# A change to a kernel

A Trainium2 kernel in raw Bass. Each change is traced through the code before it is run; then its result is given, and at the end why.

## The inputs

The reference program's inputs, by name, type and shape:

~~~text
x: float32 [32, 128, 128]
cond_1024: float32 [32, 128]
fside_Bx1x1024x16_0: float32 [32, 1, 128, 16]
itok_B_14_1018: int32 [32]
L0_cond_W_f: float32 [128, 128]
L0_cond_b_f: float32 [128]
L0_cond_W_i: float32 [128, 128]
L0_cond_b_i: float32 [128]
L0_cond_W_h: float32 [128, 128]
L0_cond_b_h: float32 [128]
L1_cond_W_router: float32 [8, 256]
L1_cond_router_bias: float32 [8]
L1_cond_s_w1: float32 [2, 256, 128]
L1_cond_s_w3: float32 [2, 256, 128]
L1_cond_s_w2: float32 [2, 128, 256]
L1_cond_r_w1: float32 [8, 128, 128]
L1_cond_r_w2: float32 [8, 128, 128]
L2_cond_W: float32 [128, 128]
L2_cond_fc_bias: float32 [128]
~~~

## The kernel

This version passes the check below. Parts that the changes do not touch are left out, as marked.

~~~python
import concourse.bass as bass
from concourse import mybir
from contextlib import ExitStack
B, S, D = 32, 128, 128
R = 16
E = 8
SHARED = 2
GB = 4
N = GB * S
GROUPS = B // GB
PAD = S + 1
EPS = 1e-8
KEEP = 0.8
BIG = 3.0e38
SU = SHARED * 2
WF, WI, WH = 0, 1, 2
W1, W3 = 3, 3 + SU
WR = 3 + 2 * SU
WL = WR + E
BLOCKS = WL + 1
class Step:
    def __init__(self, start, register=None, step=2):
        self.start, self.register, self.step = start, register, step
    def plus(self, n):
        return Step(self.start + n, self.register, self.step)
    @property
    def runs(self):
        return self.register is not None or 0 <= self.start < GROUPS
    @property
    def first(self):
        return self.register is None and self.start == 0
    @property
    def parity(self):
        return self.start % 2
    def count(self, per_group, k):
        if self.register is None:
            return self.start * per_group + k
        return self.register * (self.step * per_group) + (self.start * per_group + k)
def build(nc, xT, condT, fsT, fsR, itok, wfT, bf, wiT, bi, whT, bh, wrT, rbias, s1T, s3T, s2T, r1T, r2T, wlT, fcb,
          c_block, c_sel, c_eye, c_index, c_rank, outT):
    F32, F32R, I32 = mybir.dt.float32, mybir.dt.float32r, mybir.dt.int32
    ALU, ACT, AX = mybir.AluOpType, mybir.ActivationFunctionType, mybir.AxisListType
    with ExitStack() as ctx:
        def sb(name, shape, dt=F32):
            return ctx.enter_context(nc.sbuf_tensor(name, shape, dt))
        def sem(name):
            return ctx.enter_context(nc.semaphore(name))
        w_raw = sb("w_raw", [128, BLOCKS, 128])
        w_hi = sb("w_hi", [128, BLOCKS, 128], F32R)
        w_lo = sb("w_lo", [128, BLOCKS, 128], F32R)
        down = sb("down", [128, SU + E, 128])
        wr_raw = sb("wr_raw", [128, 2, E])
        wr_hi = sb("wr_hi", [128, E], F32R)
        wr_lo = sb("wr_lo", [128, E], F32R)
        cond = sb("cond", [128, B])
        biases = sb("biases", [128, 4])
        route_bias = sb("route_bias", [128, E])
        rank = sb("rank", [128, E])
        index = sb("index", [128, 2])
        block_mask = sb("block_mask", [128, N])
        sel_raw = sb("sel_raw", [128, E, 128])
        sel = sb("sel", [128, E, 128], F32R)
        eye_raw = sb("eye_raw", [128, 128])
        eye = sb("eye", [128, 128], F32R)
        eps_col = sb("eps_col", [128, 1])
        ones = sb("ones", [128, 128])
        scan_mask = sb("scan_mask", [128, GB * PAD])
        tok_i = sb("tok_i", [128, B], I32)
        tok_f = sb("tok_f", [128, B])
        keep = sb("keep", [128, B])
# ... lines 71 to 74 left out
        bias2 = sb("bias2", [128, B])
# ... lines 76 to 124 left out
        bank = [ctx.enter_context(nc.psum_tensor(f"bank{i}", [128, N], F32)) for i in range(8)]
        ACC, ROUTE, LOWRANK, LINEAR = bank[5], bank[6], bank[7], bank[4]
        GATE = (bank[3], bank[7])
        PAIRS = ((bank[3], bank[4]), (bank[7], bank[5]), (bank[0], bank[1]), (bank[2], bank[3]))
        w0_loaded, wup_loaded, down_loaded = sem("w0_loaded"), sem("wup_loaded"), sem("down_loaded")
        small_loaded, consts_loaded = sem("small_loaded"), sem("consts_loaded")
        x_loaded, x_res_loaded = sem("x_loaded"), sem("x_res_loaded")
        v_loaded, u_loaded, out_stored = sem("v_loaded"), sem("u_loaded"), sem("out_stored")
        w0_split, wup_split, consts_ready = sem("w0_split"), sem("wup_split"), sem("consts_ready")
        pads_ready, keep_ready, kept_counted = sem("pads_ready"), sem("keep_ready"), sem("kept_counted")
        setup_step, cond_routed, route_cond_ready = sem("setup_step"), sem("cond_routed"), sem("route_cond_ready")
# ... lines 136 to 146 left out
        shared_mm, silu_ready, h_shared_ready = sem("shared_mm"), sem("silu_ready"), sem("h_shared_ready")
        expert_mm, gate_mm, gelu_ready = sem("expert_mm"), sem("gate_mm"), sem("gelu_ready")
        h_gated_ready, down_mm = sem("h_gated_ready"), sem("down_mm")
        x2_ready, x2_hi_ready, x2_lo_ready = sem("x2_ready"), sem("x2_hi_ready"), sem("x2_lo_ready")
        v_hi_ready, v_lo_ready = sem("v_hi_ready"), sem("v_lo_ready")
        z1_mm, z1_ready, linear_mm, act2_ready = sem("z1_mm"), sem("z1_ready"), sem("linear_mm"), sem("act2_ready")
        x3_ready, out_ready = sem("x3_ready"), sem("out_ready")
        block = ctx.enter_context(nc.Block())
        GATE_STEPS = 24
        SETUP_STEPS = 11
        SMALL = 10
        TURNS = (GROUPS - 4) // 2
        def columns(g, width):
            return bass.ds(g.count(width, 0), width)
        def column(g, per_group, j):
            return bass.ds(g.count(per_group, j), 1)
        @block.sync
        def _(sp):
            def step(g):
                if g.plus(3).runs:
                    sp.wait_ge(x_lo_ready, g.plus(2).count(1, 1))
                    sp.dma_start(x_in[:], xT[:, columns(g.plus(3), N)]).then_inc(x_loaded, 16)
                if g.plus(2).runs:
                    sp.wait_ge(x1_ready, g.plus(1).count(1, 1))
                    sp.dma_start(x_res[:], xT[:, columns(g.plus(2), N)]).then_inc(x_res_loaded, 16)
                if not g.first:
                    sp.wait_ge(out_ready, g.count(1, 0))
                    sp.dma_start(v_in[:], fsT[:, columns(g, GB * R)]).then_inc(v_loaded, 16)
                    for half in range(2):
                        sp.dma_start(u_in[64 * half:64 * half + 64, :],
                                     fsR[columns(g, GB * R), :]).then_inc(u_loaded, 16)
                    sp.dma_start(outT[:, columns(g.plus(-1), N)], out_sb[:]).then_inc(out_stored, 16)
            sp.dma_start(x_in[:], xT[:, 0:N]).then_inc(x_loaded, 16)
            for n, w in enumerate((wfT, wiT, whT)):
                sp.dma_start(w_raw[:, n, :], w).then_inc(w0_loaded, 16)
            sp.dma_start(x_res[:], xT[:, 0:N]).then_inc(x_res_loaded, 16)
            sp.dma_start(w_raw[:, W1:W3, :], s1T).then_inc(wup_loaded, 16)
            sp.dma_start(w_raw[:, W3:WR, :], s3T).then_inc(wup_loaded, 16)
            sp.dma_start(w_raw[:, WR:WL, :], r1T).then_inc(wup_loaded, 16)
            sp.dma_start(w_raw[:, WL, :], wlT).then_inc(wup_loaded, 16)
            sp.dma_start(v_in[:], fsT[:, 0:GB * R]).then_inc(v_loaded, 16)
            for half in range(2):
                sp.dma_start(u_in[64 * half:64 * half + 64, :], fsR[0:GB * R, :]).then_inc(u_loaded, 16)
            sp.dma_start(down[:, 0:SU, :], s2T).then_inc(down_loaded, 16)
            sp.dma_start(down[:, SU:SU + E, :], r2T).then_inc(down_loaded, 16)
            sp.wait_ge(x_lo_ready, 1)
            sp.dma_start(x_in[:], xT[:, N:2 * N]).then_inc(x_loaded, 16)
            sp.wait_ge(x1_ready, 1)
            sp.dma_start(x_res[:], xT[:, N:2 * N]).then_inc(x_res_loaded, 16)
            sp.wait_ge(x_lo_ready, 2)
            sp.dma_start(x_in[:], xT[:, 2 * N:3 * N]).then_inc(x_loaded, 16)
            step(Step(0))
            with sp.Fori(0, TURNS) as turn:
                step(Step(1, turn))
                step(Step(2, turn))
            step(Step(GROUPS - 3))
            step(Step(GROUPS - 2))
            step(Step(GROUPS - 1))
            sp.wait_ge(out_ready, GROUPS)
            sp.dma_start(outT[:, (GROUPS - 1) * N:GROUPS * N], out_sb[:]).then_inc(out_stored, 16)
            sp.wait_ge(out_stored, 16 * (GROUPS + 1))
        @block.scalar
        def _(act):
            act.dma_start(biases[:, 0:1], bf).then_inc(small_loaded, 16)
            act.dma_start(biases[:, 1:2], bi).then_inc(small_loaded, 16)
            act.dma_start(biases[:, 2:3], bh).then_inc(small_loaded, 16)
            act.dma_start(cond[:], condT).then_inc(small_loaded, 16)
            act.dma_start(wr_raw[:], wrT).then_inc(small_loaded, 16)
            act.dma_start(route_bias[:], rbias.partition_broadcast(128)).then_inc(small_loaded, 16)
            act.dma_start(biases[:, 3:4], fcb).then_inc(small_loaded, 16)
            act.dma_start(tok_i[:], itok.partition_broadcast(128)).then_inc(small_loaded, 16)
            act.dma_start(index[:], c_index).then_inc(small_loaded, 16)
            act.dma_start(rank[:], c_rank).then_inc(small_loaded, 16)
            act.dma_start(eye_raw[:], c_eye).then_inc(consts_loaded, 16)
            act.dma_start(sel_raw[:], c_sel).then_inc(consts_loaded, 16)
            act.dma_start(block_mask[:], c_block).then_inc(consts_loaded, 16)
            def gates(g):
                if g.first:
                    act.wait_ge(small_loaded, 16 * SMALL)
                act.wait_ge(gates_mm, g.count(3, 1))
                nc.scalar.activation(forget[:], bank[0][:], ACT.Sigmoid, bias=biases[:, 0:1]).then_inc(forget_ready, 1)
                act.wait_ge(gates_mm, g.count(3, 2))
                if not g.first:
                    act.wait_ge(input_norm_ready, g.count(1, 0))
                nc.scalar.activation(inp[:], bank[1][:], ACT.Sigmoid, bias=biases[:, 1:2]).then_inc(inp_ready, 1)
                act.wait_ge(gates_mm, g.count(3, 3))
                if not g.first:
                    act.wait_ge(new_info_ready, g.count(1, 0))
                nc.scalar.activation(cand[:], bank[2][:], ACT.Identity, bias=biases[:, 2:3]).then_inc(cand_ready, 1)
            def logs(g, before):
                nc.scalar.preload_act_table_set("natural_log_exp_and_others")
                if g.runs:
                    act.wait_ge(gate_sum_ready, g.count(1, 1))
                    nc.scalar.activation(log_sum[:], gate_sum[:], ACT.Ln).then_inc(log_sum_ready, 1)
                    act.wait_ge(log_sum_ready, g.count(1, 1))
                    nc.scalar.activation(inv_sum[:], log_sum[:], ACT.Exp, scale=-1.0).then_inc(inv_sum_ready, 1)
                if before.runs:
                    act.wait_ge(log_scale_ready, before.count(1, 1))
                    nc.scalar.activation(scaling[:], log_scale[:], ACT.Exp).then_inc(scaling_ready, 1)
                    nc.scalar.activation(retained[:].rearrange("p (b s) -> p b s", b=GB),
                                         log_cum[:].rearrange("p (b s) -> p b s", b=GB)[:, :, 1:PAD],
                                         ACT.Exp).then_inc(retained_ready, 1)
                if g.runs:
                    act.wait_ge(forget_norm_ready, g.count(1, 1))
                    if g.first:
                        act.wait_ge(pads_ready, 4)
                    nc.scalar.activation(log_ret[:].rearrange("p (b s) -> p b s", b=GB)[:, :, 1:PAD],
                                         forget_norm[:].rearrange("p (b s) -> p b s", b=GB),
                                         ACT.Ln, bias=eps_col[:, 0:1]).then_inc(log_ret_ready, 1)
            def scores(g):
                nc.scalar.preload_act_table_set("sigmoid_and_others")
                act.wait_ge(logits_ready, g.count(1, 1))
                nc.scalar.activation(score[:], logits[:], ACT.Sigmoid).then_inc(score_ready, 1)
            def shared(g):
                nc.scalar.preload_act_table_set("silu_and_others")
                for s in range(SU):
                    act.wait_ge(shared_mm, g.count(SU, s + 1))
                    if s >= 2 or not g.first:
                        act.wait_ge(h_shared_ready, g.count(SU, s - 1))
                    nc.scalar.activation(silu[s % 2][:], PAIRS[s][0][:], ACT.Silu).then_inc(silu_ready, 1)
            def experts(g, prev):
                for e in range(E):
                    if e == 3:
                        linear(prev)
                    act.wait_ge(expert_mm, g.count(E, e + 1))
                    if e >= 3:
                        act.wait_ge(h_gated_ready, g.count(E, e - 2))
                    elif e == 0 and not g.first:
                        act.wait_ge(h_gated_ready, g.count(E, 0))
                    nc.scalar.activation(gelu[e % 3][:], bank[e % 3][:], ACT.Gelu).then_inc(gelu_ready, 1)
            def linear(g):
                if g.runs:
                    if g.first:
                        act.wait_ge(setup_step, SETUP_STEPS)
                    act.wait_ge(linear_mm, g.count(1, 1))
                    if not g.first:
                        act.wait_ge(x3_ready, g.count(1, 0))
                    for j in range(GB):
                        last = nc.scalar.activation(act2[:, j * S:(j + 1) * S], LINEAR[:, j * S:(j + 1) * S], ACT.Gelu,
                                                    bias=bias2[:, column(g, GB, j)])
                    last.then_inc(act2_ready, 1)
            def step(g):
                scores(g)
                if g.plus(2).runs:
                    gates(g.plus(2))
                shared(g)
                if g.plus(1).runs:
                    logs(g.plus(2), g.plus(1))
                nc.scalar.preload_act_table_set("gelu_and_others")
                experts(g, g.plus(-1))
            nc.scalar.preload_act_table_set("sigmoid_and_others")
            gates(Step(0))
            logs(Step(0), Step(-1))
            logs(Step(-1), Step(0))
            nc.scalar.preload_act_table_set("sigmoid_and_others")
            gates(Step(1))
            logs(Step(1), Step(-1))
# ... lines 304 to 312 left out
        def _(pool):
            nc.gpsimd.memset(ones[:], 1.0).then_inc(consts_ready, 1)
            nc.gpsimd.memset(out_sb[:], 0.0).then_inc(out_stored, 16)
            def split_x(g):
                pool.wait_ge(x_hi_ready, g.count(1, 1))
                nc.gpsimd.tensor_tensor(x_lo[:], x_in[:], x_hi[:].bitcast(F32), ALU.subtract)\
                    .then_inc(x_lo_ready, 1)
            def input_norms(g):
                pool.wait_ge(inv_sum_ready, g.count(1, 1))
                pool.wait_ge(inp_ready, g.count(1, 1))
                nc.gpsimd.tensor_tensor(input_norm[:], inp[:], inv_sum[:], ALU.mult).then_inc(input_norm_ready, 1)
            def new_infos(g):
                pool.wait_ge(input_norm_ready, g.count(1, 1))
                pool.wait_ge(cand_ready, g.count(1, 1))
                if not g.first:
                    pool.wait_ge(scaled_ready, g.count(1, 0))
                nc.gpsimd.tensor_tensor(new_info[:], input_norm[:], cand[:], ALU.mult).then_inc(new_info_ready, 1)
            def scale(g):
                pool.wait_ge(scaling_ready, g.count(1, 1))
                pool.wait_ge(new_info_ready, g.count(1, 1))
                if g.first:
                    pool.wait_ge(pads_ready, 4)
                nc.gpsimd.tensor_tensor(scaled[:].rearrange("p (b s) -> p b s", b=GB)[:, :, 1:PAD],
                                        scaling[:].rearrange("p (b s) -> p b s", b=GB),
                                        new_info[:].rearrange("p (b s) -> p b s", b=GB), ALU.mult)\
                    .then_inc(scaled_ready, 1)
            def residual1(g):
                pool.wait_ge(hidden_ready, g.count(1, 1))
                pool.wait_ge(x_res_loaded, g.count(16, 16))
                nc.gpsimd.tensor_tensor(x1[g.parity][:], hidden[:], x_res[:], ALU.add).then_inc(x1_ready, 1)
                pool.wait_ge(x1_hi_ready, g.count(1, 1))
                nc.gpsimd.tensor_tensor(x1_lo[g.parity][:], x1[g.parity][:], x1_hi[g.parity][:].bitcast(F32),
                                        ALU.subtract).then_inc(x1_lo_ready, 1)
            def output(g):
                if g.runs:
                    pool.wait_ge(act2_ready, g.count(1, 1))
                    pool.wait_ge(x2_ready, g.count(1, 1))
                    nc.gpsimd.tensor_tensor(x3[:], x2[:], act2[:], ALU.add).then_inc(x3_ready, 1)
                    pool.wait_ge(x3_ready, g.count(1, 1))
                    pool.wait_ge(out_stored, g.count(16, 16))
                    if g.first:
                        pool.wait_ge(setup_step, SETUP_STEPS)
                    nc.gpsimd.tensor_tensor(out_sb[:].rearrange("p (b s) -> p b s", b=GB),
                                            x3[:].rearrange("p (b s) -> p b s", b=GB),
                                            gain[:, columns(g, GB)].unsqueeze(2).to_broadcast([128, GB, S]),
                                            ALU.mult).then_inc(out_ready, 1)
            def step(g):
                nxt, after_next = g.plus(1), g.plus(2)
                if after_next.runs:
                    input_norms(after_next)
                if nxt.runs:
                    scale(nxt)
                if after_next.runs:
                    new_infos(after_next)
                if nxt.runs:
                    residual1(nxt)
                if g.plus(3).runs:
                    split_x(g.plus(3))
                if not g.first:
                    output(g.plus(-1))
            split_x(Step(0))
            input_norms(Step(0))
            new_infos(Step(0))
            scale(Step(0))
            split_x(Step(1))
            residual1(Step(0))
            input_norms(Step(1))
            new_infos(Step(1))
            split_x(Step(2))
            step(Step(0))
            with pool.Fori(0, TURNS) as turn:
                step(Step(1, turn))
                step(Step(2, turn))
            step(Step(GROUPS - 3))
            step(Step(GROUPS - 2))
# ... lines 388 to 390 left out
        def _(dve):
            def split_x(g):
                dve.wait_ge(x_loaded, g.count(16, 16))
                if not g.first:
                    dve.wait_ge(gates_mm, g.plus(-1).count(3, 3))
                nc.vector.tensor_copy(x_hi[:], x_in[:]).then_inc(x_hi_ready, 1)
            def seq(t):
                return t[:].rearrange("p (b s) -> p b s", b=GB)
            def gate_total(g):
                dve.wait_ge(forget_ready, g.count(1, 1))
                dve.wait_ge(inp_ready, g.count(1, 1))
                nc.vector.scalar_tensor_tensor(gate_sum[:], forget[:], EPS, inp[:], ALU.add, ALU.add)\
                    .then_inc(gate_sum_ready, 1)
            def normalize(g):
                dve.wait_ge(inv_sum_ready, g.count(1, 1))
                nc.vector.tensor_tensor(forget_norm[:], forget[:], inv_sum[:], ALU.mult).then_inc(forget_norm_ready, 1)
            def retention(g):
                dve.wait_ge(log_ret_ready, g.count(1, 1))
                if g.first:
                    dve.wait_ge(pads_ready, 4)
                if not g.first:
                    dve.wait_ge(retained_ready, g.count(1, 0))
                nc.vector.tensor_tensor_scan(log_cum[:], scan_mask[:], log_ret[:], 0.0, ALU.mult, ALU.add)\
                    .then_inc(log_cum_ready, 1)
                dve.wait_ge(log_cum_ready, g.count(1, 1))
                nc.vector.tensor_tensor(seq(log_scale), seq(log_cum)[:, :, S:PAD].to_broadcast([128, GB, S]),
                                        seq(log_cum)[:, :, 0:S], ALU.subtract).then_inc(log_scale_ready, 1)
            def recurrence(g):
                dve.wait_ge(scaled_ready, g.count(1, 1))
                nc.vector.tensor_tensor_scan(scaled_cum[:], scan_mask[:], scaled[:], 0.0, ALU.mult, ALU.add)\
                    .then_inc(scaled_cum_ready, 1)
                dve.wait_ge(scaled_cum_ready, g.count(1, 1))
                dve.wait_ge(retained_ready, g.count(1, 1))
                if not g.first:
                    dve.wait_ge(x1_ready, g.count(1, 0))
                for j in range(GB):
                    last = nc.vector.scalar_tensor_tensor(
                        hidden[:, j * S:(j + 1) * S], retained[:, j * S:(j + 1) * S], cond[:, column(g, GB, j)],
                        scaled_cum[:, j * PAD + 1:(j + 1) * PAD], ALU.mult, ALU.add)
                last.then_inc(hidden_ready, 1)
            def split_x1(g):
                dve.wait_ge(x1_ready, g.count(1, 1))
                nc.vector.tensor_copy(x1_hi[g.parity][:], x1[g.parity][:]).then_inc(x1_hi_ready, 1)
            def route_logits(g):
                dve.wait_ge(route_mm, g.count(1, 1))
                if g.first:
                    dve.wait_ge(route_cond_ready, 1)
                nc.vector.tensor_tensor(logits[:], ROUTE[:, 0:GB * E], route_cond[:, columns(g, GB * E)], ALU.add)\
                    .then_inc(logits_ready, 1)
            tt = nc.vector.tensor_tensor
            sc = score[:].rearrange("p (b e) -> p b e", b=GB)
            def wide(t):
                return t[:].unsqueeze(2).to_broadcast([128, GB, E])
            def per_expert(t):
                return t[:].unsqueeze(1).to_broadcast([128, GB, E])
            def gate_link(g, done):
                def link(ins, wait=True):
                    nonlocal done
                    ins.then_inc(gate_step, 1)
                    if wait:
                        dve.wait_ge(gate_step, g.count(GATE_STEPS, done))
                    done += 1
                return link
# ... lines 454 to 466 left out
            def choose_second(g):
                link = gate_link(g, 7)
                link(nc.vector.scalar_tensor_tensor(t8["rest"][:], t8["one1"][:], -BIG, t8["biased"][:],
                                                    ALU.mult, ALU.add))
                choose(g, link, "2", "rest")
            def gates_of_chosen(g):
# ... lines 473 to 475 left out
                link(nc.vector.tensor_reduce(t1["denom"][:], t8["kept"][:], AX.X, ALU.add))
                link(nc.vector.tensor_scalar(t1["denom_eps"][:], t1["denom"][:], 1e-9, None, ALU.add), wait=False)
                link(nc.vector.tensor_scalar(t1["valid"][:], t1["denom"][:], 1e-9, None, ALU.is_gt))
                link(nc.vector.reciprocal(t1["inv_denom"][:], t1["denom_eps"][:]), wait=False)
                link(nc.vector.tensor_scalar(t1["fallback"][:], t1["valid"][:], -0.5, 0.5, ALU.mult, ALU.add))
                link(tt(t1["gain_valid"][:], t1["inv_denom"][:], t1["valid"][:], ALU.mult), wait=False)
                link(tt(t8["even"][:], t8["chosen"][:], wide(t1["fallback"]), ALU.mult))
                link(tt(t8["gate_a"][:], t8["kept"][:], wide(t1["gain_valid"]), ALU.mult))
# ... lines 484 to 487 left out
            def gates_out(g):
                dve.wait_ge(gates_T_mm, g.count(1, 1))
                if not g.first:
                    dve.wait_ge(gate_mm, g.plus(-1).count(E, E))
                nc.vector.tensor_copy(gates_T[:], ROUTE[:]).then_inc(gates_T_ready, 1)
            def shared(g, s):
                dve.wait_ge(silu_ready, g.count(SU, s + 1))
                if s == 0 and not g.first:
                    dve.wait_ge(down_mm, g.plus(-1).count(E, E))
                nc.vector.scalar_tensor_tensor(h_shared[:, s, :], silu[s % 2][:], 1.0 / SHARED,
                                               PAIRS[s][1][:], ALU.mult, ALU.mult)\
                    .then_inc(h_shared_ready, 1)
            def expert(g, e):
                dve.wait_ge(gelu_ready, g.count(E, e + 1))
# ... lines 502 to 506 left out
            def residual2(g):
                dve.wait_ge(down_mm, g.count(E, E))
                if not g.first:
                    dve.wait_ge(x3_ready, g.count(1, 0))
                nc.vector.scalar_tensor_tensor(x2[:], ACC[:], 1.0 / 4, x1[g.parity][:], ALU.mult, ALU.add)\
                    .then_inc(x2_ready, 1)
                dve.wait_ge(x2_ready, g.count(1, 1))
                nc.vector.tensor_copy(x2_hi[:], x2[:]).then_inc(x2_hi_ready, 1)
                dve.wait_ge(x2_hi_ready, g.count(1, 1))
                nc.vector.tensor_tensor(x2_lo[:], x2[:], x2_hi[:].bitcast(F32), ALU.subtract).then_inc(x2_lo_ready, 1)
            def split_v(g):
                dve.wait_ge(v_loaded, g.count(16, 16))
# ... lines 519 to 524 left out
            def mask_z1(g):
                if g.runs:
                    dve.wait_ge(z1_mm, g.count(1, 1))
                    nc.vector.tensor_tensor(z1[:], block_mask[:], LOWRANK[:], ALU.mult).then_inc(z1_ready, 1)
            setup = [0]
            def link(ins):
                setup[0] += 1
                ins.then_inc(setup_step, 1)
                dve.wait_ge(setup_step, setup[0])
            nc.vector.memset(eps_col[:], EPS).then_inc(pads_ready, 1)
            nc.vector.memset(log_ret[:], 0.0).then_inc(pads_ready, 1)
            nc.vector.memset(scaled[:], 0.0).then_inc(pads_ready, 1)
            link(nc.vector.memset(scan_mask[:], 1.0))
            nc.vector.memset(seq(scan_mask)[:, :, 0:1], 0.0).then_inc(pads_ready, 1)
            dve.wait_ge(w0_loaded, 48)
            nc.vector.tensor_copy(w_hi[:, 0:W1, :], w_raw[:, 0:W1, :]).then_inc(w0_split, 1)
            split_x(Step(0))
            dve.wait_ge(w0_split, 1)
            nc.vector.tensor_tensor(w_lo[:, 0:W1, :], w_raw[:, 0:W1, :], w_hi[:, 0:W1, :].bitcast(F32), ALU.subtract)\
                .then_inc(w0_split, 1)
            dve.wait_ge(small_loaded, 16 * SMALL)
            nc.vector.tensor_scalar(keep[:], cond[:], KEEP, None, ALU.is_lt).then_inc(keep_ready, 1)
            link(nc.vector.tensor_copy(tok_f[:], tok_i[:]))
            link(nc.vector.tensor_scalar(hit_a[:], tok_f[:], index[:, 0:1], None, ALU.is_equal))
            link(nc.vector.tensor_scalar(hit_b[:], tok_f[:], index[:, 1:2], None, ALU.is_equal))
            link(nc.vector.tensor_tensor(hit_a[:], hit_a[:], hit_b[:], ALU.add))
            link(nc.vector.tensor_scalar(bias2[:], cond[:], biases[:, 3:4], None, ALU.add))
            link(nc.vector.tensor_copy(wr_hi[:], wr_raw[:, 0, :]))
            link(nc.vector.tensor_tensor(wr_lo[:], wr_raw[:, 0, :], wr_hi[:].bitcast(F32), ALU.subtract))
            gate_total(Step(0))
            normalize(Step(0))
            retention(Step(0))
            dve.wait_ge(wup_loaded, 64)
            for a, b in ((W1, WR), (WR, BLOCKS)):
                nc.vector.tensor_copy(w_hi[:, a:b, :], w_raw[:, a:b, :]).then_inc(wup_split, 1)
                dve.wait_ge(wup_split, 1 if a == W1 else 3)
                nc.vector.tensor_tensor(w_lo[:, a:b, :], w_raw[:, a:b, :], w_hi[:, a:b, :].bitcast(F32), ALU.subtract)\
                    .then_inc(wup_split, 1)
                if a == W1:
                    recurrence(Step(0))
                    split_x(Step(1))
                    split_x1(Step(0))
            dve.wait_ge(kept_counted, 1)
            link(nc.vector.tensor_scalar(all_zero[:], bank[6][:, 0:B], 0.0, None, ALU.is_equal))
            link(nc.vector.tensor_tensor(hit_b[:], all_zero[:], hit_a[:], ALU.mult))
            dve.wait_ge(cond_routed, 1)
            nc.vector.tensor_copy(route_cond[:], bank[7][:, 0:B * E]).then_inc(route_cond_ready, 1)
            nc.vector.tensor_tensor(gain[:], hit_b[:], keep[:], ALU.max).then_inc(keep_ready, 1)
            dve.wait_ge(keep_ready, 2)
            dve.wait_ge(route_cond_ready, 1)
            link(nc.vector.tensor_scalar(gain[:], gain[:], 1.0, None, ALU.add))
            assert setup[0] == SETUP_STEPS
            dve.wait_ge(consts_loaded, 48)
            dve.wait_ge(consts_ready, 1)
            nc.vector.tensor_copy(eye[:], eye_raw[:]).then_inc(consts_ready, 1)
            nc.vector.tensor_copy(sel[:], sel_raw[:]).then_inc(consts_ready, 1)
            nc.vector.memset(gate_parts[:].bitcast(F32), 0.0).then_inc(consts_ready, 1)
            dve.wait_ge(consts_ready, 4)
            gate_total(Step(1))
            normalize(Step(1))
            retention(Step(1))
            split_x(Step(2))
            route_logits(Step(0))
            def step(g):
                nxt, after_next, prev = g.plus(1), g.plus(2), g.plus(-1)
                choose_first(g)
                if not g.first:
                    split_v(prev)
                if after_next.runs:
                    gate_total(after_next)
                choose_second(g)
                shared(g, 0)
                shared(g, 1)
                shared(g, 2)
                shared(g, 3)
                gates_of_chosen(g)
                if after_next.runs:
                    normalize(after_next)
                if not g.first:
                    mask_z1(prev)
                gates_out(g)
                if after_next.runs:
                    retention(after_next)
                for e in range(E):
                    expert(g, e)
                    if e == 1 and nxt.runs:
                        recurrence(nxt)
                    if e == 3 and nxt.runs:
                        split_x1(nxt)
                    if e == 4 and g.plus(3).runs:
                        split_x(g.plus(3))
                if nxt.runs:
                    route_logits(nxt)
                residual2(g)
# ... lines 619 to 628 left out
        def _(pe):
            def split_product(out, w, hi, lo, start=True, stop=True):
                nc.tensor.matmul(out, w_hi[:, w, :], hi, start=start, stop=False)
                nc.tensor.matmul(out, w_lo[:, w, :], hi, start=False, stop=False)
                return nc.tensor.matmul(out, w_hi[:, w, :], lo, start=False, stop=stop)
            def gates(g):
                if g.first:
                    pe.wait_ge(w0_split, 2)
                elif g.start <= 2:
                    pe.wait_ge(cand_ready, g.start)
                else:
                    pe.wait_ge(gelu_ready, g.plus(-3).count(E, E))
                pe.wait_ge(x_hi_ready, g.count(1, 1))
                pe.wait_ge(x_lo_ready, g.count(1, 1))
                for n in (WF, WI, WH):
                    split_product(bank[n][:], n, x_hi[:], x_lo[:]).then_inc(gates_mm, 1)
            def route(g):
                pe.wait_ge(x1_hi_ready, g.count(1, 1))
                pe.wait_ge(x1_lo_ready, g.count(1, 1))
                if g.first:
                    pe.wait_ge(route_cond_ready, 1)
                else:
                    pe.wait_ge(gates_T_ready, g.count(1, 0))
                for j in range(GB):
                    out = ROUTE[:, j * E:(j + 1) * E]
                    hi, lo = (t[g.parity][:, j * S:(j + 1) * S] for t in (x1_hi, x1_lo))
                    nc.tensor.matmul(out, hi, wr_hi[:], start=True, stop=False)
                    nc.tensor.matmul(out, hi, wr_lo[:], start=False, stop=False)
                    last = nc.tensor.matmul(out, lo, wr_hi[:], start=False, stop=True)
                last.then_inc(route_mm, 1)
            def shared(g):
                if g.first:
                    pe.wait_ge(wup_split, 4)
                for s in range(SU):
                    if s == 0 and not g.first:
                        pe.wait_ge(h_gated_ready, g.count(E, 0))
                    elif s == 1 and not g.first:
                        pe.wait_ge(x2_ready, g.count(1, 0))
                    elif s == 2:
                        if g.plus(2).runs:
# ... lines 669 to 671 left out
                    elif s == 3:
                        pe.wait_ge(silu_ready, g.count(SU, 1))
                    hi, lo = x1_hi[g.parity][:], x1_lo[g.parity][:]
                    split_product(PAIRS[s][0][:], W1 + s, hi, lo)
                    split_product(PAIRS[s][1][:], W3 + s, hi, lo).then_inc(shared_mm, 1)
            def transpose_gates(g):
                pe.wait_ge(gate_parts_ready, g.count(1, 1))
                if g.first:
                    pe.wait_ge(consts_ready, 4)
                for j in range(GB):
                    last = nc.tensor.matmul(ROUTE[:, j * S:(j + 1) * S], gate_parts[:, j, :], eye[:],
                                            start=True, stop=True)
                last.then_inc(gates_T_mm, 1)
            def low_rank(g):
                if g.runs:
                    pe.wait_ge(x2_lo_ready, g.count(1, 1))
                    pe.wait_ge(v_lo_ready, g.count(1, 1))
                    if g.plus(1).runs:
                        pe.wait_ge(silu_ready, g.plus(1).count(SU, 2))
                    v = v_parts[:].rearrange("p h k -> p (h k)")
                    nc.tensor.matmul(LOWRANK[:], v, x2_hi[:], start=True, stop=False)
                    nc.tensor.matmul(LOWRANK[:], v, x2_lo[:], start=False, stop=True).then_inc(z1_mm, 1)
            def linear(g):
                if g.runs:
                    if g.plus(1).runs:
                        pe.wait_ge(h_shared_ready, g.plus(1).count(SU, 1))
                    split_product(LINEAR[:], WL, x2_hi[:], x2_lo[:], stop=False)
                    pe.wait_ge(z1_ready, g.count(1, 1))
                    pe.wait_ge(u_loaded, g.count(32, 32))
                    nc.tensor.matmul(LINEAR[:], u_in[:], z1[:], start=False, stop=True).then_inc(linear_mm, 1)
            def up(g, e):
                if e < 3:
                    if e == 0:
                        pe.wait_ge(h_shared_ready, g.count(SU, SU))
                else:
                    pe.wait_ge(gelu_ready, g.count(E, e - 2))
                split_product(bank[e % 3][:], WR + e, x1_hi[g.parity][:], x1_lo[g.parity][:]).then_inc(expert_mm, 1)
            def spread_gate(g, e):
                if e == 0:
                    pe.wait_ge(gates_T_ready, g.count(1, 1))
                if e == 1 and not g.first:
                    pe.wait_ge(z1_ready, g.count(1, 0))
                if e >= 2:
                    pe.wait_ge(h_gated_ready, g.count(E, e - 1))
                nc.tensor.matmul(GATE[e % 2][:], sel[:, e, :], gates_T[:], start=True, stop=True).then_inc(gate_mm, 1)
            def shared_down(g):
                if g.first:
                    pe.wait_ge(down_loaded, 32)
                else:
                    pe.wait_ge(x2_ready, g.count(1, 0))
                pe.wait_ge(h_shared_ready, g.count(SU, SU))
                for s in range(SU):
                    nc.tensor.matmul(ACC[:], down[:, s, :], h_shared[:, s, :], start=(s == 0), stop=False)
            def expert_down(g, e):
                pe.wait_ge(h_gated_ready, g.count(E, e + 1))
                nc.tensor.matmul(ACC[:], down[:, SU + e, :], h_gated[e % 3][:], start=False, stop=(e == E - 1))\
                    .then_inc(down_mm, 1)
            def step(g):
                prev = g.plus(-1)
                if g.plus(2).runs:
                    gates(g.plus(2))
                shared(g)
                if not g.first:
                    low_rank(prev)
                shared_down(g)
                if not g.first:
                    linear(prev)
                up(g, 0)
                transpose_gates(g)
                up(g, 1)
                spread_gate(g, 0)
                for e in range(E):
                    if e + 2 < E:
                        up(g, e + 2)
                    if e + 1 < E:
                        spread_gate(g, e + 1)
                    elif g.plus(1).runs:
                        route(g.plus(1))
                    expert_down(g, e)
            gates(Step(0))
            pe.wait_ge(keep_ready, 1)
            pe.wait_ge(consts_ready, 1)
            nc.tensor.matmul(bank[6][:, 0:B], ones[:], keep[:], start=True, stop=True).then_inc(kept_counted, 1)
            for b in range(B):
                last = nc.tensor.matmul(bank[7][:, b * E:(b + 1) * E], cond[:, b:b + 1].to_broadcast([128, 128]),
                                        wr_raw[:, 1, :], start=True, stop=True)
            last.then_inc(cond_routed, 1)
            gates(Step(1))
            route(Step(0))
            step(Step(0))
            with pe.Fori(0, TURNS) as turn:
                step(Step(1, turn))
                step(Step(2, turn))
# ... lines 765 to 769 left out
_OUT = (D, B * S)
def kernel(x, cond_1024, fside_Bx1x1024x16_0, itok_B_14_1018, L0_cond_W_f, L0_cond_b_f, L0_cond_W_i, L0_cond_b_i,
# ... lines 772 to 775 left out
    from concourse.bass_utils import run_bass_kernel_spmd
    def lay(a, *axes):
        a = np.asarray(a)
        return np.ascontiguousarray(a.transpose(*axes) if axes else a)
# ... lines 780 to 784 left out
    block_mask = np.where(sequence[:, None] == np.arange(N)[None, :] // S, f(1.0 / (D * R)), f(0)).astype(f)
    sel = np.zeros((128, E, 128), f)
    for e in range(E):
        sel[e, e, :] = 1
        sel[E + e, e, :] = 1
    arrays = {
        "xT": lay(np.asarray(x).reshape(B * S, D), 1, 0),
        "condT": lay(cond_1024, 1, 0),
        "fsT": lay(fside[:, 0], 1, 0, 2).reshape(D, B * R),
        "fsR": lay(fside[:, 0], 0, 2, 1).reshape(B * R, D),
        "itok": lay(itok_B_14_1018),
        "wfT": lay(L0_cond_W_f, 1, 0), "bf": lay(L0_cond_b_f).reshape(D, 1),
        "wiT": lay(L0_cond_W_i, 1, 0), "bi": lay(L0_cond_b_i).reshape(D, 1),
        "whT": lay(L0_cond_W_h, 1, 0), "bh": lay(L0_cond_b_h).reshape(D, 1),
        "wrT": lay(np.asarray(L1_cond_W_router).reshape(E, 2, D), 2, 1, 0),
        "rbias": lay(L1_cond_router_bias),
        "s1T": lay(s_w1.reshape(SU, 128, D), 2, 0, 1),
        "s3T": lay(s_w3.reshape(SU, 128, D), 2, 0, 1),
        "s2T": lay(s_w2.reshape(SHARED, D, 2, 128), 3, 0, 2, 1).reshape(128, SU, D),
        "r1T": lay(L1_cond_r_w1, 2, 0, 1),
        "r2T": lay(L1_cond_r_w2, 2, 0, 1),
        "wlT": lay(L2_cond_W, 1, 0), "fcb": lay(L2_cond_fc_bias).reshape(D, 1),
        "c_block": block_mask,
        "c_sel": sel,
        "c_eye": np.eye(128, dtype=f),
        "c_index": np.stack([k, k - D], 1).astype(f),
        "c_rank": np.ascontiguousarray(np.broadcast_to((E - np.arange(E)).astype(f), (128, E))),
    }
    nc = bacc.Bacc("TRN2", target_bir_lowering=False, num_devices=1)
    args = [nc.dram_tensor(f"in_{n}", a.shape, mybir.dt.from_np(a.dtype), kind="ExternalInput").ap()
            for n, a in arrays.items()]
    out = nc.dram_tensor("out_T", _OUT, mybir.dt.float32, kind="ExternalOutput").ap()
    build(nc, *args, out)
    r = run_bass_kernel_spmd(nc, [{f"in_{n}": a for n, a in arrays.items()}], core_ids=[0])
    outT = r.results[0]["out_T"]
    return np.ascontiguousarray(np.asarray(outT).reshape(D, B, S).transpose(1, 2, 0))
~~~

## The check

Each version is built for the chip and then run in the instruction-level simulator with its race detector on. The run must end, and the outputs must be finite and agree with the reference within bounds. A version can fail by a data race, a semaphore race, a deadlock, NaN or inf, wrong values, a read of memory that it has not written, or a refusal by the build. The simulator fills memory that was never written with NaN and refuses most reads of bytes that still belong to an earlier tile. The race detector takes semaphore waits and drains, with what follows from them, as order. Queue order serves between TensorE's matmuls and transposes, except in the row-tile case below; on another engine it does not order a compute instruction's write after an earlier compute instruction's read, whatever the distance. It also counts as data races, when nothing orders them, two engines on one PSUM bank and 32-partition quadrant, reads included; two matmuls from different row tiles of one tiling mode into one bank and quadrant; and two Pool instructions in which different Q7 cores both read or both write the same 16 partitions, the cores being counted from each operand's start partition. A wait on an engine's compute instruction covers its earlier compute instructions. Most reads of SBUF or PSUM bytes last written under another tensor's name are refused, padding included.

## Change 1, to the kernel above

~~~diff
--- before.py
+++ after.py
@@ -36,8 +36,9 @@
         if self.register is None:
             return self.start * per_group + k
         return self.register * (self.step * per_group) + (self.start * per_group + k)
-def build(nc, xT, condT, fsT, fsR, itok, wfT, bf, wiT, bi, whT, bh, wrT, rbias, s1T, s3T, s2T, r1T, r2T, wlT, fcb,
-          c_block, c_sel, c_eye, c_index, c_rank, outT):
+COND, BIASES, ROUTER, ROUTE_BIAS, INDEX, RANK = 0, B, B + 4, B + 4 + 2 * E, B + 4 + 3 * E, B + 6 + 3 * E
+SMALL = RANK + E
+def build(nc, xT, small_in, fsT, fsR, itok, gatesT, s1T, s3T, s2T, r1T, r2T, wlT, c_block, c_sel, c_eye, outT):
     F32, F32R, I32 = mybir.dt.float32, mybir.dt.float32r, mybir.dt.int32
     ALU, ACT, AX = mybir.AluOpType, mybir.ActivationFunctionType, mybir.AxisListType
     with ExitStack() as ctx:
@@ -49,14 +50,16 @@
         w_hi = sb("w_hi", [128, BLOCKS, 128], F32R)
         w_lo = sb("w_lo", [128, BLOCKS, 128], F32R)
         down = sb("down", [128, SU + E, 128])
-        wr_raw = sb("wr_raw", [128, 2, E])
+        small = sb("small", [128, SMALL])
+        wr_raw = small[:, ROUTER:ROUTER + 2 * E].rearrange("p (h e) -> p h e", h=2)
         wr_hi = sb("wr_hi", [128, E], F32R)
         wr_lo = sb("wr_lo", [128, E], F32R)
-        cond = sb("cond", [128, B])
-        biases = sb("biases", [128, 4])
-        route_bias = sb("route_bias", [128, E])
-        rank = sb("rank", [128, E])
-        index = sb("index", [128, 2])
+        cond = small[:, COND:COND + B]
+        biases = small[:, BIASES:BIASES + 4]
+        route_bias = small[:, ROUTE_BIAS:ROUTE_BIAS + E]
+        rank = small[:, RANK:RANK + E]
+        index = small[:, INDEX:INDEX + 2]
+        cond_weight = sb("cond_weight", [128, B, E])
         block_mask = sb("block_mask", [128, N])
         sel_raw = sb("sel_raw", [128, E, 128])
         sel = sb("sel", [128, E, 128], F32R)
@@ -154,7 +157,6 @@
         block = ctx.enter_context(nc.Block())
         GATE_STEPS = 24
         SETUP_STEPS = 11
-        SMALL = 10
         TURNS = (GROUPS - 4) // 2
         def columns(g, width):
             return bass.ds(g.count(width, 0), width)
@@ -177,8 +179,7 @@
                                      fsR[columns(g, GB * R), :]).then_inc(u_loaded, 16)
                     sp.dma_start(outT[:, columns(g.plus(-1), N)], out_sb[:]).then_inc(out_stored, 16)
             sp.dma_start(x_in[:], xT[:, 0:N]).then_inc(x_loaded, 16)
-            for n, w in enumerate((wfT, wiT, whT)):
-                sp.dma_start(w_raw[:, n, :], w).then_inc(w0_loaded, 16)
+            sp.dma_start(w_raw[:, 0:W1, :], gatesT).then_inc(w0_loaded, 16)
             sp.dma_start(x_res[:], xT[:, 0:N]).then_inc(x_res_loaded, 16)
             sp.dma_start(w_raw[:, W1:W3, :], s1T).then_inc(wup_loaded, 16)
             sp.dma_start(w_raw[:, W3:WR, :], s3T).then_inc(wup_loaded, 16)
@@ -207,22 +208,15 @@
             sp.wait_ge(out_stored, 16 * (GROUPS + 1))
         @block.scalar
         def _(act):
-            act.dma_start(biases[:, 0:1], bf).then_inc(small_loaded, 16)
-            act.dma_start(biases[:, 1:2], bi).then_inc(small_loaded, 16)
-            act.dma_start(biases[:, 2:3], bh).then_inc(small_loaded, 16)
-            act.dma_start(cond[:], condT).then_inc(small_loaded, 16)
-            act.dma_start(wr_raw[:], wrT).then_inc(small_loaded, 16)
-            act.dma_start(route_bias[:], rbias.partition_broadcast(128)).then_inc(small_loaded, 16)
-            act.dma_start(biases[:, 3:4], fcb).then_inc(small_loaded, 16)
+            nc.scalar.preload_act_table_set("sigmoid_and_others")
+            act.dma_start(small[:], small_in).then_inc(small_loaded, 16)
             act.dma_start(tok_i[:], itok.partition_broadcast(128)).then_inc(small_loaded, 16)
-            act.dma_start(index[:], c_index).then_inc(small_loaded, 16)
-            act.dma_start(rank[:], c_rank).then_inc(small_loaded, 16)
             act.dma_start(eye_raw[:], c_eye).then_inc(consts_loaded, 16)
             act.dma_start(sel_raw[:], c_sel).then_inc(consts_loaded, 16)
             act.dma_start(block_mask[:], c_block).then_inc(consts_loaded, 16)
             def gates(g):
                 if g.first:
-                    act.wait_ge(small_loaded, 16 * SMALL)
+                    act.wait_ge(small_loaded, 32)
                 act.wait_ge(gates_mm, g.count(3, 1))
                 nc.scalar.activation(forget[:], bank[0][:], ACT.Sigmoid, bias=biases[:, 0:1]).then_inc(forget_ready, 1)
                 act.wait_ge(gates_mm, g.count(3, 2))
@@ -294,7 +288,6 @@
                     logs(g.plus(2), g.plus(1))
                 nc.scalar.preload_act_table_set("gelu_and_others")
                 experts(g, g.plus(-1))
-            nc.scalar.preload_act_table_set("sigmoid_and_others")
             gates(Step(0))
             logs(Step(0), Step(-1))
             logs(Step(-1), Step(0))
@@ -371,14 +364,14 @@
                 if not g.first:
                     output(g.plus(-1))
             split_x(Step(0))
+            split_x(Step(1))
             input_norms(Step(0))
             new_infos(Step(0))
             scale(Step(0))
-            split_x(Step(1))
             residual1(Step(0))
+            split_x(Step(2))
             input_norms(Step(1))
             new_infos(Step(1))
-            split_x(Step(2))
             step(Step(0))
             with pool.Fori(0, TURNS) as turn:
                 step(Step(1, turn))
@@ -442,7 +435,7 @@
             def wide(t):
                 return t[:].unsqueeze(2).to_broadcast([128, GB, E])
             def per_expert(t):
-                return t[:].unsqueeze(1).to_broadcast([128, GB, E])
+                return t.unsqueeze(1).to_broadcast([128, GB, E])
             def gate_link(g, done):
                 def link(ins, wait=True):
                     nonlocal done
@@ -536,41 +529,46 @@
             nc.vector.memset(scaled[:], 0.0).then_inc(pads_ready, 1)
             link(nc.vector.memset(scan_mask[:], 1.0))
             nc.vector.memset(seq(scan_mask)[:, :, 0:1], 0.0).then_inc(pads_ready, 1)
-            dve.wait_ge(w0_loaded, 48)
+            dve.wait_ge(w0_loaded, 16)
             nc.vector.tensor_copy(w_hi[:, 0:W1, :], w_raw[:, 0:W1, :]).then_inc(w0_split, 1)
             split_x(Step(0))
             dve.wait_ge(w0_split, 1)
             nc.vector.tensor_tensor(w_lo[:, 0:W1, :], w_raw[:, 0:W1, :], w_hi[:, 0:W1, :].bitcast(F32), ALU.subtract)\
                 .then_inc(w0_split, 1)
-            dve.wait_ge(small_loaded, 16 * SMALL)
-            nc.vector.tensor_scalar(keep[:], cond[:], KEEP, None, ALU.is_lt).then_inc(keep_ready, 1)
+            dve.wait_ge(small_loaded, 32)
+            nc.vector.tensor_tensor(cond_weight[:], cond.unsqueeze(2).to_broadcast([128, B, E]),
+                                    wr_raw[:, 1, :].unsqueeze(1).to_broadcast([128, B, E]), ALU.mult)\
+                .then_inc(keep_ready, 1)
+            nc.vector.tensor_scalar(keep[:], cond, KEEP, None, ALU.is_lt).then_inc(keep_ready, 1)
             link(nc.vector.tensor_copy(tok_f[:], tok_i[:]))
             link(nc.vector.tensor_scalar(hit_a[:], tok_f[:], index[:, 0:1], None, ALU.is_equal))
             link(nc.vector.tensor_scalar(hit_b[:], tok_f[:], index[:, 1:2], None, ALU.is_equal))
             link(nc.vector.tensor_tensor(hit_a[:], hit_a[:], hit_b[:], ALU.add))
-            link(nc.vector.tensor_scalar(bias2[:], cond[:], biases[:, 3:4], None, ALU.add))
+            link(nc.vector.tensor_scalar(bias2[:], cond, biases[:, 3:4], None, ALU.add))
             link(nc.vector.tensor_copy(wr_hi[:], wr_raw[:, 0, :]))
             link(nc.vector.tensor_tensor(wr_lo[:], wr_raw[:, 0, :], wr_hi[:].bitcast(F32), ALU.subtract))
+            def split_up_weights(a, b, done):
+                nc.vector.tensor_copy(w_hi[:, a:b, :], w_raw[:, a:b, :]).then_inc(wup_split, 1)
+                dve.wait_ge(wup_split, done + 1)
+                nc.vector.tensor_tensor(w_lo[:, a:b, :], w_raw[:, a:b, :], w_hi[:, a:b, :].bitcast(F32), ALU.subtract)\
+                    .then_inc(wup_split, 1)
+            split_x(Step(1))
             gate_total(Step(0))
             normalize(Step(0))
             retention(Step(0))
             dve.wait_ge(wup_loaded, 64)
-            for a, b in ((W1, WR), (WR, BLOCKS)):
-                nc.vector.tensor_copy(w_hi[:, a:b, :], w_raw[:, a:b, :]).then_inc(wup_split, 1)
-                dve.wait_ge(wup_split, 1 if a == W1 else 3)
-                nc.vector.tensor_tensor(w_lo[:, a:b, :], w_raw[:, a:b, :], w_hi[:, a:b, :].bitcast(F32), ALU.subtract)\
-                    .then_inc(wup_split, 1)
-                if a == W1:
-                    recurrence(Step(0))
-                    split_x(Step(1))
-                    split_x1(Step(0))
+            split_up_weights(W1, WR, 0)
+            recurrence(Step(0))
+            split_x1(Step(0))
+            split_x(Step(2))
+            split_up_weights(WR, BLOCKS, 2)
             dve.wait_ge(kept_counted, 1)
             link(nc.vector.tensor_scalar(all_zero[:], bank[6][:, 0:B], 0.0, None, ALU.is_equal))
             link(nc.vector.tensor_tensor(hit_b[:], all_zero[:], hit_a[:], ALU.mult))
             dve.wait_ge(cond_routed, 1)
             nc.vector.tensor_copy(route_cond[:], bank[7][:, 0:B * E]).then_inc(route_cond_ready, 1)
             nc.vector.tensor_tensor(gain[:], hit_b[:], keep[:], ALU.max).then_inc(keep_ready, 1)
-            dve.wait_ge(keep_ready, 2)
+            dve.wait_ge(keep_ready, 3)
             dve.wait_ge(route_cond_ready, 1)
             link(nc.vector.tensor_scalar(gain[:], gain[:], 1.0, None, ALU.add))
             assert setup[0] == SETUP_STEPS
@@ -583,7 +581,6 @@
             gate_total(Step(1))
             normalize(Step(1))
             retention(Step(1))
-            split_x(Step(2))
             route_logits(Step(0))
             def step(g):
                 nxt, after_next, prev = g.plus(1), g.plus(2), g.plus(-1)
@@ -717,10 +714,8 @@
             def shared_down(g):
                 if g.first:
                     pe.wait_ge(down_loaded, 32)
-                else:
-                    pe.wait_ge(x2_ready, g.count(1, 0))
-                pe.wait_ge(h_shared_ready, g.count(SU, SU))
                 for s in range(SU):
+                    pe.wait_ge(h_shared_ready, g.count(SU, s + 1))
                     nc.tensor.matmul(ACC[:], down[:, s, :], h_shared[:, s, :], start=(s == 0), stop=False)
             def expert_down(g, e):
                 pe.wait_ge(h_gated_ready, g.count(E, e + 1))
@@ -734,10 +729,10 @@
                 if not g.first:
                     low_rank(prev)
                 shared_down(g)
+                transpose_gates(g)
                 if not g.first:
                     linear(prev)
                 up(g, 0)
-                transpose_gates(g)
                 up(g, 1)
                 spread_gate(g, 0)
                 for e in range(E):
@@ -749,13 +744,11 @@
                         route(g.plus(1))
                     expert_down(g, e)
             gates(Step(0))
-            pe.wait_ge(keep_ready, 1)
+            pe.wait_ge(keep_ready, 2)
             pe.wait_ge(consts_ready, 1)
             nc.tensor.matmul(bank[6][:, 0:B], ones[:], keep[:], start=True, stop=True).then_inc(kept_counted, 1)
-            for b in range(B):
-                last = nc.tensor.matmul(bank[7][:, b * E:(b + 1) * E], cond[:, b:b + 1].to_broadcast([128, 128]),
-                                        wr_raw[:, 1, :], start=True, stop=True)
-            last.then_inc(cond_routed, 1)
+            nc.tensor.matmul(bank[7][:, 0:B * E], ones[:], cond_weight[:].rearrange("p b e -> p (b e)"),
+                             start=True, stop=True).then_inc(cond_routed, 1)
             gates(Step(1))
             route(Step(0))
             step(Step(0))
@@ -789,26 +782,26 @@
         sel[E + e, e, :] = 1
     arrays = {
         "xT": lay(np.asarray(x).reshape(B * S, D), 1, 0),
-        "condT": lay(cond_1024, 1, 0),
+        "small": np.concatenate([
+            lay(cond_1024, 1, 0),
+            np.stack([np.asarray(a) for a in (L0_cond_b_f, L0_cond_b_i, L0_cond_b_h, L2_cond_fc_bias)], 1),
+            lay(np.asarray(L1_cond_W_router).reshape(E, 2, D), 2, 1, 0).reshape(D, 2 * E),
+            np.broadcast_to(np.asarray(L1_cond_router_bias), (128, E)),
+            np.stack([k, k - D], 1).astype(f),
+            np.broadcast_to((E - np.arange(E)).astype(f), (128, E))], 1),
         "fsT": lay(fside[:, 0], 1, 0, 2).reshape(D, B * R),
         "fsR": lay(fside[:, 0], 0, 2, 1).reshape(B * R, D),
         "itok": lay(itok_B_14_1018),
-        "wfT": lay(L0_cond_W_f, 1, 0), "bf": lay(L0_cond_b_f).reshape(D, 1),
-        "wiT": lay(L0_cond_W_i, 1, 0), "bi": lay(L0_cond_b_i).reshape(D, 1),
-        "whT": lay(L0_cond_W_h, 1, 0), "bh": lay(L0_cond_b_h).reshape(D, 1),
-        "wrT": lay(np.asarray(L1_cond_W_router).reshape(E, 2, D), 2, 1, 0),
-        "rbias": lay(L1_cond_router_bias),
+        "gatesT": lay(np.stack([np.asarray(a) for a in (L0_cond_W_f, L0_cond_W_i, L0_cond_W_h)]), 2, 0, 1),
         "s1T": lay(s_w1.reshape(SU, 128, D), 2, 0, 1),
         "s3T": lay(s_w3.reshape(SU, 128, D), 2, 0, 1),
         "s2T": lay(s_w2.reshape(SHARED, D, 2, 128), 3, 0, 2, 1).reshape(128, SU, D),
         "r1T": lay(L1_cond_r_w1, 2, 0, 1),
         "r2T": lay(L1_cond_r_w2, 2, 0, 1),
-        "wlT": lay(L2_cond_W, 1, 0), "fcb": lay(L2_cond_fc_bias).reshape(D, 1),
+        "wlT": lay(L2_cond_W, 1, 0),
         "c_block": block_mask,
         "c_sel": sel,
         "c_eye": np.eye(128, dtype=f),
-        "c_index": np.stack([k, k - D], 1).astype(f),
-        "c_rank": np.ascontiguousarray(np.broadcast_to((E - np.arange(E)).astype(f), (128, E))),
     }
     nc = bacc.Bacc("TRN2", target_bir_lowering=False, num_devices=1)
     args = [nc.dram_tensor(f"in_{n}", a.shape, mybir.dt.from_np(a.dtype), kind="ExternalInput").ap()
~~~

### Trace

**Step 1. The hunks in order.**
- Constants and signature: `COND`…`RANK`, module-level `SMALL`; `build` takes `small_in` and `gatesT`.
- SBUF: five small tensors become views of `small`; `cond_weight` `[128, B, E]` is new.
- Local `SMALL = 10` is removed.
- SP: one DMA into `w_raw[:, 0:W1, :]` (`w0_loaded`).
- ACT: the sigmoid preload moves to the front; two DMAs raise `small_loaded`, with a wait of 32.
- Pool: `split_x(Step(1))` and `split_x(Step(2))` move earlier.
- `per_expert` drops `[:]`.
- DVE setup: waits 16 and 32; `cond_weight` raises `keep_ready`; `split_up_weights`; `split_x(Step(1))` and `split_x(Step(2))` move; the gain wait becomes 3.
- PE `shared_down`: the `x2_ready` wait is removed and the `h_shared_ready` wait goes into the loop; bank 5.
- PE `step`: `transpose_gates` moves before `linear(prev)`; banks 6 and 4.
- PE setup: one matmul into bank 7; `keep_ready` wait of 2.
- Host arrays are repacked.

**Step 2. Do the packed columns agree?** Offsets are COND 0, BIASES 32, ROUTER 36, ROUTE_BIAS 52, INDEX 60, RANK 62, and SMALL is 70. The host concatenates 32+4+16+8+2+8 = 70, in that order. `arrays` runs xT, small, fsT, fsR, itok, gatesT, s1T, s3T, s2T, r1T, r2T, wlT, c_block, c_sel, c_eye, which is the order of `build`. The views total 280 bytes per partition, as the old five did, and `cond_weight` adds 1 KiB. The full SBUF total cannot be formed from the printed lines.

**Step 3. DMA counts.** `gatesT` is stacked and transposed to `[128, 3, 128]`, which matches `w_raw[:, 0:W1, :]`. It gives 16, and DVE waits for 16. `small` and `tok_i` give 32 together, and both waiters ask for the full 32, so no partial count can satisfy them. Those bytes are written before `cond_weight`, `keep` and the gate activations read them.

**Step 4. `keep_ready` and the new matmul.** The increments are `cond_weight` (1), `keep` (2) and `gain` (3), all on DVE. PE's wait for 2 covers `cond_weight` and `keep`. The DVE wait for 3 precedes the in-place `gain` update. The matmul takes fp32 `ones` `[128,128]` and 256 fp32 moving columns, 1 KiB in bank 7, within one bank. `consts_ready` 1 covers `ones`. Each result is the sum over partitions of cond × weight, the value the 32 former matmuls formed. Both inputs of the DVE product start at partition 0.

**Step 5. Does the moved x splitting deadlock or overwrite?** DVE `split_x(Step(1))` asks `x_loaded` 32 and `gates_mm` 3. The second x DMA is issued after `x_lo_ready` 1, which Pool's first split gives, and `gates(Step(0))` needs only `w0_split` 2 and the first splits. Pool's second split waits for `x_hi_ready` 2, which follows `gates_mm` 3, so `x_lo` is free.

For `split_x(Step(2))` DVE asks `gates_mm` 6. PE reaches `gates(Step(1))` after `keep_ready` 2 and the two setup matmuls, and then asks `cand_ready` 1 and the second splits, all of which are available. DVE has not passed `kept_counted` by then, but PE needs nothing past it. Pool places its third split after `residual1(Step(0))`, whose `x1_hi_ready` comes from DVE's `split_x1(Step(0))`, issued before `split_x(Step(2))`. The chain ends.

**Step 6. `wup_split`.** The first call waits for 1 and leaves 2; the second waits for 3 and leaves 4. PE's `shared` asks 4. These are the old values.

**Step 7. Is the removed `x2_ready` wait still covered?** In `shared(g)`, `s == 1 and not g.first` has `pe.wait_ge(x2_ready, g.count(1, 0))`. It stands earlier on the same PE queue, so the previous `residual2` read of `ACC` has ended. That removal closes.

**Step 8. Was the full `h_shared_ready` wait also protecting the bank?** `ACC` is `bank[5]`, and `PAIRS[1]` is `(bank[7], bank[5])`. So `shared(g)` with s = 1 puts its W3 product in bank 5, and DVE `shared(g, 1)` reads `PAIRS[s][1][:]`, which is all of bank 5.

Before, all four `h_shared_ready` counts preceded the first `ACC` matmul. Now, with g = 0, the loop at s = 0 waits for `g.count(SU, 1)` = 1 and issues `nc.tensor.matmul(ACC[:], down[:, 0, :], h_shared[:, 0, :], start=True, ...)`. Count 1 is raised by DVE `shared(0, 0)`, whose PSUM operand is bank 4. DVE `shared(0, 1)` comes after it and raises count 2.

**Step 9. Can another wait order that read before the write?** At g = 0 PE passes `wup_split` 4; then, at s = 3, `silu_ready` 1; then `down_loaded` 32; then `h_shared_ready` 1. `low_rank` is skipped. Lines 669 to 671, inside the s == 2 branch under `g.plus(2).runs`, are left out and not guessed at; PE passes them before issuing its own s = 2 product into banks 0 and 1.

For g = 1, `low_rank(Step(0))` asks `silu_ready` 4 + 2 = 6. That shows ACT has read bank 7 for s = 1, but says nothing of DVE's read of bank 5. The first `ACC` matmul needs `h_shared_ready` 5, and the read finishes at 6. A middle group and group 7 repeat this.

In the other direction, DVE `shared(g, 1)` waits for `silu_ready` only, which does not depend on `shared_down`. The read and the write have no order either way.

**Step 10. Does the hardware tolerate it?** Both cover all four quadrants of bank 5. The Trainium skill's PSUM page says TensorE writing while VectorE reads one bank and quadrant raises `PSUM_COLLISION`, with no arbitration. The matmul also overwrites the W3 product that DVE needs. This is a data race even before values are considered.

**Step 11. The remaining reorder.** `transpose_gates(g)` asks `gate_parts_ready`. Its DVE producers follow the four shared products, whose PE work is already issued, and partly lie in left-out lines. `mask_z1(prev)` needs only `low_rank(prev)`, still earlier on PE. `linear(prev)` then gets `z1_ready`. No cycle appears in the printed lines. The `h_shared_ready` wait for s = 3 precedes `transpose_gates`, so bank 4 is free for `linear`.

**Step 12. Weighing.** Setup, packing and the split moves hold on the printed lines. The fault is the first `ACC` matmul against DVE's s = 1 read of bank 5. It is unordered already at group 0, and the race detector needs no unlucky timing to report it. Wrong values could follow, but the race would be met first. The forecast is a data race on PSUM bank 5.

Verdict before the run: it fails with a data race (chance of passing: 4 in 100).

### Result

The version failed with a data race.

~~~text
PsumBankConflict: PSUM bank conflict (core 0): PE WRITE(bank5) and the earlier DVE READ(bank5) both use PSUM bank 5, partitions 0-31, and nothing orders them: the earlier instruction is DVE instruction #61 and engine PE is only synchronized with DVE instructions through #60.
Prior Instruction I-993 : DVE TensorScalarPtr wait:S[silu_ready]>=2 out=[dt.float32@h_shared_set+512:[[2048, 128], [1, 512]]] in=[dt.float32@silu1_set:[[512, 128], [1, 512]], 0.5, dt.float32@bank5_set:[[512, 128], [1, 512]]] op0=AluOpType.mult reverse0=False op1=AluOpType.mult reverse1=False apply_transpose=False is_tensor_scalar_addr=False is_scalar_tensor_tensor=True is_tensor_tensor_scan=False negate_second_output=False  update:S[h_shared_ready]++1
Current Instruction I-2003 :  PE Matmult wait:S[h_shared_ready]>=1 out=[dt.float32@bank5_set:[[512, 128], [1, 512]]] in=[dt.float32@h_shared_set:[[2048, 128], [1, 512]], dt.float32@down_set:[[1536, 128], [1, 128]]] start_tensor_calc=True stop_tensor_calc=False tile_size=(128, 128) tile_position=(0, 0) 
~~~

## Trying a fix

Steps 8 and 9 found this fault: the message's PE write of bank5 at `h_shared_ready` >= 1 is the first `ACC` matmul, and DVE instruction #61, behind `silu_ready` >= 2, is `shared(0, 1)` reading `PAIRS[1][1]`. The first matmul must wait for count 2 of its group.

~~~diff
--- before.py
+++ after.py
@@ -716,5 +716,5 @@
                     pe.wait_ge(down_loaded, 32)
                 for s in range(SU):
-                    pe.wait_ge(h_shared_ready, g.count(SU, s + 1))
+                    pe.wait_ge(h_shared_ready, g.count(SU, max(s + 1, 2)))
                     nc.tensor.matmul(ACC[:], down[:, s, :], h_shared[:, s, :], start=(s == 0), stop=False)
             def expert_down(g, e):
~~~

The waits in a group become 2, 2, 3 and 4, so DVE's read of bank 5 ends before `ACC` is first written. DVE reaches count 2 without anything from `shared_down`, so no cycle is added. Banks 2 and 3 stay covered by count 4 before `transpose_gates`. What remains is a second fault hidden behind the first, in the moved x splits, the earlier transpose or a left-out line; the printed waits show none. Chance of passing: 91 in 100.

The patched version passed the check.

The run confirms that the one changed wait passes the check (the patched version was not run on a chip). The patch cures the fault and adds no more order than needed: it gives up only the overlap of the first `ACC` matmul with DVE's s = 1 product. One reading in the forecast holds only within a group: for a later group, DVE `shared(g, 0)` does wait for `down_mm`, which follows the previous group's `shared_down`.

## Why change 1 failed

The deciding rule is the checker's bank and quadrant rule, stated under the check. In the passing kernel `pe.wait_ge(h_shared_ready, g.count(SU, SU))` before the loop covered DVE's read. The Trainium skill's PSUM page says that on silicon colliding reads return wrong data. A chip could also be harmed, since nothing keeps the matmul from overwriting an operand not yet consumed (not run).

The trace in hindsight. Step 8 decided it, by placing `ACC` and `PAIRS[1][1]` on bank 5; step 9 showed that no other printed wait orders the two accesses.

Steps 1 and 2 miscount. "five small tensors become views" and "as the old five did" should both say six: `wr_raw`, `cond`, `biases`, `route_bias`, `rank` and `index`. The total of 280 bytes is right.

Step 9 left lines 669 to 671 unguessed, and the result shows that they do not order this read. Step 11 says that the DVE producers follow the four shared products. That holds for `gates_of_chosen(g)`, but `choose_first(g)` and `choose_second(g)` run before those products. The step also rested partly on left-out lines. The patched version settles for the checker the SBUF total left open in step 2 and the doubt of step 11, since it differs from the failing version only in the wait. No second fault showed.

To carry over. When one wait for a full count is split into per-item waits before matmuls, check which PSUM banks the old count also released, because an output bank may still hold an operand that a later item reads.
